# Placement of the GpSimd low-half computation of the second layer's convolution weights relative to the per-image pipeline

A Trainium2 kernel in raw Bass, reviewed for correctness before it was run.

## The reference

~~~python
import numpy as np
import jax
import jax.numpy as jnp
def _softmax(x, axis=-1):
    return jax.nn.softmax(x, axis=axis)
def _gelu(x):
    return jax.nn.gelu(x, approximate=True)
def _silu(x):
    return jax.nn.silu(x)
def _sigmoid(x):
    return jax.nn.sigmoid(x)
def _layernorm(x, axis=-1, eps=1e-5):
    m = jnp.mean(x, axis=axis, keepdims=True)
    v = jnp.var(x, axis=axis, keepdims=True)
    return (x - m) / jnp.sqrt(v + eps)
def _scatter_add(tgt, idx, src, axis=0):
    return tgt.at[idx].add(src)
def _segment_sum(src, seg, n):
    return jax.ops.segment_sum(src, seg, n)
kernel_name = 'mk_conv_preact_d2_conv_nchw512_6dc32e'
def setup_inputs(seed: int = 0):
    np.random.seed(seed)
    _w = jnp.asarray
    def _rec_inputs():
        import jax
        import jax.numpy as jnp
        _gk = jax.random.key(seed)
        x = -9.26e-05 + 0.9999 * jax.random.normal(jax.random.fold_in(_gk, 1), (32, 512, 48, 48), jnp.float32)
        return x
    x = _rec_inputs()
    def _L0_conv_setup():
        import jax, jax.numpy as jnp
        import numpy as np
        K = 3
        M = 4
        key = jax.random.key(seed)
        ks = jax.random.split(key, 10)
        N, C, H, W = (32, 512, 48, 48)
        Cm = C // M
        P = 512
        sc = 0.05
        x = jax.random.normal(ks[0], (N, C, H, W), jnp.float32)
        Wc = jax.random.normal(ks[1], (Cm, C), jnp.float32) * sc
        bc = jax.random.normal(ks[2], (Cm,), jnp.float32) * sc
        Wkk = jax.random.normal(ks[3], (K * K,), jnp.float32) * sc
        bkk = jax.random.normal(ks[4], (K * K,), jnp.float32) * sc
        Wck = jax.random.normal(ks[5], (Cm, 2), jnp.float32) * sc
        bck = jax.random.normal(ks[6], (Cm,), jnp.float32) * sc
        b_ad = jax.random.normal(ks[7], (Cm,), jnp.float32) * sc
        Wf = jax.random.normal(ks[8], (P, Cm), jnp.float32) * sc
        bf = jax.random.normal(ks[9], (P,), jnp.float32) * sc
        return {'x': x, 'Wc': Wc, 'bc': bc, 'Wkk': Wkk, 'bkk': bkk, 'Wck': Wck, 'bck': bck, 'b_ad': b_ad, 'Wf': Wf, 'bf': bf}
    _L0_conv_all = _L0_conv_setup()
    _L0_conv_in = {k: v for k, v in _L0_conv_all.items() if k in ('Wc', 'bc', 'Wkk', 'bkk', 'Wck', 'bck', 'b_ad', 'Wf', 'bf', )}
    del _L0_conv_all
    def _L1_conv_setup():
        import jax, jax.numpy as jnp
        import numpy as np
        key = jax.random.key(seed)
        k1, k2 = jax.random.split(key)
        B, Cin, Cout, K, H, W = (32, 16, 16, 3, 256, 256)
        x = jax.random.normal(k1, (1, B * Cin, H, W), dtype=jnp.float32)
        kernels = jax.random.normal(k2, (B * Cout, Cin, K, K), dtype=jnp.float32)
        return {'x': x, 'kernels': kernels, 'batch_size': B}
    _L1_conv_all = _L1_conv_setup()
    _L1_conv_in = {k: v for k, v in _L1_conv_all.items() if k in ('kernels', )}
    del _L1_conv_all
    return {
        "x": x,
        "L0_conv_Wc": _L0_conv_in["Wc"],
        "L0_conv_bc": _L0_conv_in["bc"],
        "L0_conv_Wkk": _L0_conv_in["Wkk"],
        "L0_conv_bkk": _L0_conv_in["bkk"],
        "L0_conv_Wck": _L0_conv_in["Wck"],
        "L0_conv_bck": _L0_conv_in["bck"],
        "L0_conv_b_ad": _L0_conv_in["b_ad"],
        "L0_conv_Wf": _L0_conv_in["Wf"],
        "L0_conv_bf": _L0_conv_in["bf"],
        "L1_conv_kernels": _L1_conv_in["kernels"],
    }
def reference(x, L0_conv_Wc, L0_conv_bc, L0_conv_Wkk, L0_conv_bkk, L0_conv_Wck, L0_conv_bck, L0_conv_b_ad, L0_conv_Wf, L0_conv_bf, L1_conv_kernels):
    import jax
    import jax.numpy as jnp
    def _L0_conv_ref(x, Wc, bc, Wkk, bkk, Wck, bck, b_ad, Wf, bf):
        import jax, jax.numpy as jnp
        import numpy as np
        K = 3
        M = 4
        N, C, H, W = x.shape
        Cm = Wc.shape[0]
        k = K
        pad = (k - 1) // 2
        f = jax.nn.relu(jnp.einsum('oc,nchw->nohw', Wc, x) + bc[None, :, None, None])
        gk1 = jax.nn.relu(jnp.mean(x, axis=(2, 3)) @ Wc.T + bc)
        g_kern = (gk1[:, :, None] * Wkk[None, None, :] + bkk[None, None, :]).reshape(N, Cm, k, k)
        xm = x.reshape(N, C, k, H // k, k, W // k).max(axis=(3, 5))
        sk = jax.nn.relu(jnp.einsum('oc,nckl->nokl', Wc, xm) + bc[None, :, None, None])
        gs = jnp.stack([g_kern, sk], axis=2)
        dynW = jax.nn.relu(jnp.einsum('oj,ncjkl->nockl', Wck, gs) + bck[None, :, None, None, None])
        def conv_one(fn, wn):
            return jax.lax.conv_general_dilated(fn[None], wn, window_strides=(1, 1), padding=[(pad, pad), (pad, pad)])[0]
        y = jax.vmap(conv_one)(f, dynW) + b_ad[None, :, None, None]
        out = jnp.einsum('oc,nchw->nohw', Wf, y) + bf[None, :, None, None]
        return out
    def _L1_conv_ref(x, kernels, batch_size):
        import jax, jax.numpy as jnp
        import numpy as np
        return jax.lax.conv_general_dilated(x, kernels, window_strides=(1, 1), padding='SAME', dimension_numbers=('NCHW', 'OIHW', 'NCHW'), feature_group_count=batch_size)
    def _gn(v, G=32, eps=1e-5):
        B_, C_, H_, W_ = v.shape
        g = v.reshape(B_, G, C_ // G, H_, W_)
        m = jnp.mean(g, axis=(2, 3, 4), keepdims=True)
        s = jnp.var(g, axis=(2, 3, 4), keepdims=True)
        return ((g - m) / jnp.sqrt(s + eps)).reshape(v.shape)
    def _ln_c(v, eps=1e-6):
        m = jnp.mean(v, axis=1, keepdims=True)
        s = jnp.var(v, axis=1, keepdims=True)
        return (v - m) / jnp.sqrt(s + eps)
    def _ln_t(v, eps=1e-5):
        m = jnp.mean(v, axis=-1, keepdims=True)
        s = jnp.var(v, axis=-1, keepdims=True)
        return (v - m) / jnp.sqrt(s + eps)
    def _to_tokens(v):
        B_, C_, H_, W_ = v.shape
        return v.reshape(B_, C_, H_ * W_).transpose(0, 2, 1)
    def _from_tokens(t, like):
        B_, C_, H_, W_ = like.shape
        return t.transpose(0, 2, 1).reshape(B_, C_, H_, W_)
    x = x + _L0_conv_ref(_gn(x), L0_conv_Wc, L0_conv_bc, L0_conv_Wkk, L0_conv_bkk, L0_conv_Wck, L0_conv_bck, L0_conv_b_ad, L0_conv_Wf, L0_conv_bf)
    x = x + _L1_conv_ref(_gn(x), L1_conv_kernels, 32)
    return x
_drawn_inputs = setup_inputs
def setup_inputs(seed=0):
    import zlib
    import numpy as np
    out = dict(_drawn_inputs(seed))
    spreads = {}
    factors = {'L0_conv_bc': 8.0,
     'L0_conv_Wkk': 64.0,
     'L0_conv_bkk': 27.782,
     'L0_conv_b_ad': 44.279,
     'L0_conv_bf': 24.515}
    for name, (base, spread) in spreads.items():
        noise = np.random.default_rng([zlib.crc32(name.encode()), seed]).standard_normal(out[name].shape)
        drawn = base * np.exp(spread * noise) if base else spread * noise
        out[name] = jnp.asarray(drawn.astype(out[name].dtype))
    for name, factor in factors.items():
        out[name] = (out[name] * factor).astype(out[name].dtype)
    return out
~~~

## The kernel before

This version deadlocked:

~~~text
DeadlockException: Deadlock detected!
simulate(): machine quiescent with 71 timeline(s) still parked — deadlock:
  core 0 I-1501: parked on SemWait { wait: SyncWait { sync_type: semaphore, id: 147, ant_name: Some("dyn_g"), wait_mode: sem_ge_imm, wait_value: Some(1), wait_reg: None }, receive_overhead_ns: 8 }
  core 0 I-1503: parked on DeviceAcquire { device: Engine { engine: Activation, component: WAIT_STAGE }, role: OTHER, parts: DeviceParts { mask: 65535, mode: 0 } }
  core 0 I-1505: parked on DeviceAcquire { device: Engine { engine: Activation, component: WAIT_STAGE }, role: OTHER, parts: DeviceParts { mask: 65535, mode: 0 } }
  core 0 I-1507: parked on DeviceAcquire { device: Engine { engine: Activation, component: WAIT_STAGE }, role: OTHER, parts: DeviceParts { mask: 65535, mode: 0 } }
  core 0 I-1509: parked on DeviceAcquire { device: Engine { engine: Activation, component: WAIT_STAGE }, role: OTHER, parts: DeviceParts { mask: 65535, mode: 0 } }
  core 0 I-1511: parked on DeviceAcquire { device: Engine { engine: Activation, component: WAIT_STAGE }, role: OTHER, parts: DeviceParts { mask: 65535, mode: 0 } }
  core 0 I-1513: parked on DeviceAcquire { device: Engine { engine: Activation, component: WAIT_STAGE }, role: OTHER, parts: DeviceParts { mask: 65535, mode: 0 } }
  core 0 I-1515: parked on DeviceAcquire { device: Engine { engine: Activation, component: WAIT_STAGE }, role: OTHER, parts: DeviceParts { mask: 65535, mode: 0 } }
[cut]
~~~

Parts that the change does not touch are left out, as marked.

~~~python
from contextlib import ExitStack
import concourse.bass as bass
from concourse import mybir
F32 = mybir.dt.float32
F32R = mybir.dt.float32r
F16 = mybir.dt.float16
ALU = mybir.AluOpType
ACT = mybir.ActivationFunctionType
AX = mybir.AxisListType
P = 128
N, C, H, W = 32, 512, 48, 48
Q = C // P
PX = H * W
CM = 128
TAPS = 9
GC = 16
GQ = P // GC
G = C // GC
OR_ = 6
IR = OR_ + 2
NB = H // OR_
M6 = OR_ * GC
BW = NB * W
ROW = 512
AT = 64
TILES = [(0, 10), (10, 10), (20, 10), (30, 10), (40, 8)]
NT = len(TILES)
MAXW = 480
EPS = 1e-5
XSCALE = 256.0
WSCALE = 8192.0
XS_RING, HL_RING, U_RING = 5, 4, 2
C_BANKS = 3
X_SLOTS = 7
X1_SLOTS = 1
T_SLOTS = 3
T_SLOT = [0, 1, 2, 0]
UNITS = NT * Q
CUNITS = Q * OR_
PAIRS = G // 2
PER_CHUNK = PAIRS // Q
EARLY = {1: (0, 1), 2: (2, 3)}
WROWS = 16
NW = H // WROWS
WM = W // 2
WN = WROWS * WM
FREQ = 4
FREQ_ORDER = (2, 3, 0, 1)
B_BANK = [0, 1, 2, 3, 4, 5, 6, 0, 2, 3, 4, 5]
PER_B = NW * FREQ
POOL_TILES = 2
POOL_Y = 2
EARLY_GROUPS = 4
AHEAD = XS_RING
C_AT = {0: 0, 4: 1, 8: 2, 11: 3}
CELL = 16
BANDS = H // CELL
BAND = CELL * W
HALF = BAND // 2
SQUARE_AFTER = {6: 0, 14: 1, 22: 2}
ROOT_AFTER = 23
GATES_AFTER = 29
MOMENTS_AT = {0: (2, 0), 1: (2, 1), 2: (3, 0), 3: (3, 1), 4: (0, 0), 5: (0, 1)}
MAXIMA_AT = {7: 2, 9: 3, 10: 0}
PREP_MEANS_AT = 6
GROUP_MEAN_AFTER = 7
PREP_VARIANCES_AT = 8
GROUP_VARIANCE_AFTER = 9
PREP_SCALED_AT = 10
CENTRED_AT = 11
KERNEL_INPUTS_AFTER = 12
KERNELS_AFTER = 13
X1_SUMS_AT = 12
X_HIGH_AFTER = {27: (0, 1), 30: (2, 3), 31: (4,)}
X_LOW_AT = {13: (0, 1), 14: (2, 3), 15: (4,)}
GATES = 2 * TAPS
def x_slot(c, odd):
    return c if c < 1 else c + 3 * odd
def partition_of(p):
    return GC * {0: 6, 7: 7}.get(p, p - 1)
CONSTS = 8
K_PARTS = 3
T_DMAS = 3
def build(nc, x, wct, bc, kks_in, wrow_in, b_ad, wft, bf, kt, out):
    x_d = x.rearrange("n (q p) h w -> n q p (h w)", q=Q)
    scratch = nc.dram_tensor("x1_rows", (N, Q, OR_, P, ROW), F32, kind="Internal").ap()
# ... lines 87 to 89 left out
    with ExitStack() as ctx:
        def sb(name, shape, dt=F32):
            return ctx.enter_context(nc.sbuf_tensor(name, shape, dt))
        def sb_twice(name, shape):
            with nc.sbuf_tensor(name + "_sums", shape, F32) as plain:
                pass
            return plain, sb(name, shape, F32R)
        def bank(name):
            return ctx.enter_context(nc.psum_tensor(name, [P, 512], F32))
        def sem(name):
            return ctx.enter_context(nc.semaphore(name))
# ... lines 101 to 139 left out
        pac = ctx.enter_context(nc.psum_tensor("pac", [P, C_BANKS, 512], F32))
        pb = ctx.enter_context(nc.psum_tensor("pb", [P, 2, 512], F32))
        pd = ctx.enter_context(nc.psum_tensor("pd", [P, 2, 512], F32))
# ... lines 143 to 148 left out
        k_scaled = sem("k_scaled")
        k_hi = sem("k_hi")
        k_lo = sem("k_lo")
        kmax_all = sem("kmax_all")
        kmax_part = sem("kmax_part")
# ... lines 154 to 210 left out
        t_in = [sem(f"t_in{c}") for c in range(Q)]
        stored = [sem(f"stored{c}") for c in range(Q)]
        def f32(ap):
            return ap.bitcast(F32)
        dyn_acc = pac[:, :, 0:3 * CM]
        vh_flat = vh_sums[:, :, :, :].rearrange("p r k m -> p (r k m)")
        vl_flat = vl_sums[:, :, :, :].rearrange("p r k m -> p (r k m)")
        un_flat = un[:, :, :, :].rearrange("p a b w -> p (a b w)")
        x1b = vh_flat[:, 0:OR_ * BW].rearrange("p (a k m) -> p a k m", a=1, k=OR_)
        junk = vh_flat[:, OR_ * BW:2 * OR_ * BW]
        wcs = vl_flat[:, 0:C].rearrange("p (q m) -> p q m", q=Q)
        wrow = vl_flat[:, C:C + TAPS * CM]
        wc = vl_flat[:, C + TAPS * CM:2 * C + TAPS * CM].rearrange("p (q m) -> p q m", q=Q)
        middle = vl_flat[:, 2 * C + TAPS * CM:2 * C + (TAPS + 3) * CM].rearrange("p (d m) -> p d m", d=3)
        mrow = un_flat[:, 400:400 + Q * W].rearrange("p (q w) -> p q w", q=Q)
        bc_rows = x1b[:, 0, 0, 0:2 * CM].rearrange("p (a m) -> p a m", a=2)
        wf_once = vl_flat[:, 0:C]
        xb = big[:, 0:X_SLOTS * PX].rearrange("p (s m) -> p s m", m=PX)
        tb = big[:, X_SLOTS * PX:].rearrange("p (a j b w) -> p a j b w", a=T_SLOTS, j=GQ, w=W)
        stage_flat = big[:, X_SLOTS * PX + T_SLOTS * GQ * BW - G * M6 * 3:]
        stage = stage_flat.rearrange("p (g m) -> p g m", m=M6)
        kh_flat = k_h[:, :, :, :].rearrange("p g t m -> p (g t m)")
        kl_flat = k_l[:, :, :, :].rearrange("p g t m -> p (g t m)")
        kt_once = un_flat[:, 0:kt.shape[0] * kt.shape[1] * kt.shape[2] // P]
        kt_flat = kt.rearrange("c g m -> (c g m)").rearrange("(p m) -> p m", p=P)
        def kernel_part(i):
            m = GQ * BW
            b = (2, 0, 1)[i]
            return stage_flat[:, b * m:(b + 1) * m], kh_flat[:, b * m:(b + 1) * m], kl_flat[:, b * m:(b + 1) * m]
        def t_slot(c):
            return tb[:, T_SLOT[c], :, :, :]
        def xs_at(half, i, m):
            lo = i % XS_RING * MAXW
            return xs[:, half, lo:lo + m]
        cent = xs_sums[:, 0, PX:PX + Q * GATES].rearrange("p (q g) -> p q g", q=Q)
        def bst_of(c):
            at = PX + c % 2 * 2 * BANDS * 6
            return xs_sums[:, c // 2, at:at + 2 * BANDS * 6].rearrange("p (b s) -> p b s", s=6)
        def y_rows(half, k):
            return xs[:, half, 0:PX].rearrange("p (b k w) -> p k b w", k=OR_, w=W)[:, k]
        def f_tile(t):
            nr = TILES[t][1]
            at = H - 8
            home = un_flat if t == NT - 1 else (vh_flat, vl_flat)[t % 2][:, at * FREQ * WM:]
            return home[:, 0:nr * (W + 2)].rearrange("p (r w) -> p r w", w=W + 2)
        def v_tile(v, t):
            r0, nr = TILES[t]
            return v[:, r0:r0 + nr, :, :]
        def b_bank(i):
            k = B_BANK[i]
            home = pd[:, k] if k < 2 else pac[:, k - 2] if k < 5 else pb[:, k - 5]
            return home[:, 0:WN]
        def y_tile(half, t):
            return xs[:, half, t * WROWS * W:(t + 1) * WROWS * W]
        def y_sum(t):
            return xs_sums[:, 1, t * WROWS * W:(t + 1) * WROWS * W]
        def y_columns(t, odd):
            return y_sum(t).rearrange("p (m two) -> p m two", two=2)[:, :, odd]
        def pair_banks(p):
            return pb if p % 2 else pd
        def reached(eng, semaphore, value):
            if not isinstance(value, int) or value > 0:
                eng.wait_ge(semaphore, value)
        def images(eng, step):
            step(0, 0, d=False)
            step(1, 1)
            with nc.Fori(2, N - 2, 2, engines=[eng.engine], hint_back_edge=True) as n:
                step(n, 0)
                step(n + 1, 1)
            step(N - 2, 0)
            step(N - 1, 1, more=False)
        block = ctx.enter_context(nc.Block())
        @block.sync
        def _(sp):
            def load_x(n, odd, c):
                if isinstance(n, int) and n == 1 and c:
                    sp.wait_ge(max_done, Q)
                sp.dma_start(xb[:, x_slot(c, odd), :], x_d[n, c]).then_inc(x_in[c], 16)
            def load_w(n):
                sp.dma_start(wrow[0:GATES + 1, :], wrow_in).then_inc(w_in, 16)
                sp.dma_start(wc, wct).then_inc(w_in, 16)
            def write_x1(n, c):
                dst, made = sc_w[n, c, :, :, AT:AT + BW], n * CUNITS + (c + 1) * OR_
                sp.wait_ge(x1_done, made)
                sp.dma_start(dst, x1b[:, c % X1_SLOTS]).then_inc(x1_out[c], 16)
            def write_means(n):
                behind, ahead = sc_m[n, 0, :, :, AT + BW:AT + BW + W], sc_m[n, OR_ - 1, :, :, AT - W:AT]
                sp.wait_ge(mrow_done, n + 1)
                sp.dma_start(behind, mrow).then_inc(behind_out, 16)
                sp.dma_start(ahead, mrow).then_inc(ahead_out, 16)
            def load_t(n, c):
                written = (n + 1) * 16
                above, below = partition_of(0), partition_of(IR - 1)
                dst = t_slot(c).rearrange("p j b w -> p j (b w)")
                whole = sc_k[n, c, :, :, AT:AT + BW]
                over = sc_k[n, c, M6 - GC:M6, :, AT - W:AT - W + BW]
                under = sc_k[n, c, 0:GC, :, AT + W:AT + W + BW]
                sp.wait_ge(x1_out[c], written)
                if c == 0:
                    sp.wait_ge(behind_out, written)
                    sp.wait_ge(ahead_out, written)
                if T_SLOT[c] in T_SLOT[:c]:
                    sp.wait_ge(stored[T_SLOT.index(T_SLOT[c])], written)
                else:
                    sp.wait_ge(stored[Q - 1 if c == 0 else c], written)
                sp.dma_start(dst[0:M6], whole).then_inc(t_in[c], 16)
                sp.dma_start(dst[above:above + GC], over).then_inc(t_in[c], 16)
                sp.dma_start(dst[below:below + GC], under).then_inc(t_in[c], 16)
            def store(n, c):
                dst, made = out[n, c], n * PAIRS + (c + 1) * PER_CHUNK
                sp.wait_ge(out_done, made)
                sp.dma_start(dst, t_slot(c)[0:M6].rearrange("p j b w -> p (j b w)")).then_inc(stored[c], 16)
            def step(n, odd, d=True, more=True):
                if more:
                    load_x(n + 1, 1 - odd, 1)
                if not isinstance(n, int) or n >= 2:
                    store(n - 2, Q - 1)
                if d:
                    if isinstance(n, int) and n == 1:
                        sp.wait_ge(k_lo, K_PARTS)
                    write_means(n - 1)
                    load_t(n - 1, 0)
                if more:
                    load_x(n + 1, 1 - odd, 2)
                if d:
                    load_t(n - 1, 1)
                if more:
                    load_x(n + 1, 1 - odd, 3)
                if d:
                    load_t(n - 1, 2)
                if more:
                    sp.wait_ge(b_mm, (n + 1) * PER_B)
                    load_w(n + 1)
                write_x1(n, 0)
                if more:
                    load_x(n + 1, 1 - odd, 0)
                if d:
                    store(n - 1, 0)
                write_x1(n, 1)
                if d:
                    load_t(n - 1, Q - 1)
                    store(n - 1, 1)
                write_x1(n, 2)
                if d:
                    store(n - 1, 2)
                write_x1(n, 3)
            for c in range(Q):
                sp.dma_start(xb[:, x_slot(c, 0), :], x_d[0, c]).then_inc(x_in[c], 16)
            sp.wait_ge(vec_const, 1)
            for dst, src in ((wf_once, wft), (kks[0:GATES, :], kks_in),
                             (gates[32:33, :], bc.rearrange("(a p) -> a p", a=1)),
                             (badc[:, 0:1], b_ad.rearrange("(p a) -> p a", a=1)), (bfc[:, :], bf),
                             (bc_rows[0:1, 0, :], bc.rearrange("(a p) -> a p", a=1)),
                             (bc_rows[32:33, 0, :], bc.rearrange("(a p) -> a p", a=1)), (kt_once, kt_flat)):
                sp.dma_start(dst, src).then_inc(const_in, 16)
            load_w(0)
            sp.wait_ge(bands_zero, 1)
            for p in range(IR):
                lo, hi = max(0, p - 2), min(OR_ - 1, p)
                k, at = partition_of(p), 2 - p + lo
                sp.dma_start(stage[k:k + GC, :, lo * GC:(hi + 1) * GC],
                             kt[:, :, at * GC:(at + hi - lo + 1) * GC]).then_inc(kt_in, 16)
            images(sp, step)
            store(N - 2, Q - 1)
            write_means(N - 1)
            for c in range(Q - 1):
                load_t(N - 1, c)
            store(N - 1, 0)
            load_t(N - 1, Q - 1)
            for c in range(1, Q):
                store(N - 1, c)
            for c in range(Q):
                sp.wait_ge(stored[c], (N + 1 if c else N) * 16)
        @block.gpsimd
        def _(pool):
            pool.memset(stage, 0.0).then_inc(bands_zero, 1)
            for c in range(1, Q):
                pool.memset(token[:, c:c + 1], 0.0).then_inc(stored[c], 16)
            pool.memset(ind[:, :, :], 1.0).then_inc(pool_const, 1)
            for n, sign in enumerate((1, -1)):
                pool.wait_ge(pool_const, n + 1)
                pool.affine_select(out=ind[:, :, :], in_=ind[:, :, :], compare_op=ALU.is_ge, fill=0.0, base=0,
                                   pattern=[[-sign * GQ, GC], [-sign, GQ]], channel_multiplier=sign).then_inc(pool_const, 1)
            pool.wait_ge(kmax_part, 1)
            pool.partition_all_reduce(kout[:, 1:2], kout[:, 0:1], P, bass.bass_isa.ReduceOp.max).then_inc(kmax_all, 1)
            for i in range(K_PARTS):
                pool.wait_ge(k_hi, i + 1)
                scaled, high, low = kernel_part(i)
                pool.tensor_tensor(low, scaled, high, ALU.subtract).then_inc(k_lo, 1)
            def d_groups(n, groups):
                for g in groups:
                    pool.wait_ge(hl_hi, n * G + g + 1)
                    pool.tensor_tensor(hl[:, g % HL_RING, 1, :, 1:W + 1], un[:, g % U_RING], hl[:, g % HL_RING, 0, :, 1:W + 1],
                                       ALU.subtract).then_inc(hl_lo, 1)
            def dyn_sums(n):
                first, mid = dynl_sums[:, :, 0:2, :], dynl_sums[:, :, 2:4, :]
                pool.wait_ge(dyn_f, n + 1)
                pool.tensor_tensor(mid[:, :, 0, :], first[:, :, 0, :], first[:, :, 1, :], ALU.add).then_inc(dyn_sum, 1)
                pool.wait_ge(dyn_sum, n + 1)
                pool.tensor_tensor(mid[:, :, 1, :], mid[:, :, 0, :], middle, ALU.subtract)
                pool.tensor_tensor(mid[:, :, 0, :], mid[:, :, 0, :], middle, ALU.add).then_inc(dyn_g, 1)
            def v_sums(n, t):
                nr = TILES[t][1]
                f, v = f_tile(t), v_tile(vl_sums, t)
                if t == 0:
                    reached(pool, sq_done, n * Q)
                some = ones[:, 0:2 * nr].rearrange("p (r two) -> p r two", two=2)
                pool.tensor_tensor(f[:, :, 0:W + 2:W + 1], some, some, ALU.subtract).then_inc(pad_done, 1)
                pool.wait_ge(pad_done, n * NT + t + 1)
                pool.wait_ge(f_done, n * NT + t + 1)
                if t == 0:
                    pool.wait_ge(dyn_done, n + 1)
                pool.tensor_tensor(v[:, :, 0:2, :].rearrange("p r k m -> p r m k"), f[:, :, 2:W + 2].rearrange("p r (m k) -> p r m k", k=2),
                                   f[:, :, 0:W].rearrange("p r (m k) -> p r m k", k=2), ALU.subtract)
                even, odd = (f[:, :, 1 + i:1 + i + W - 1:2] for i in range(2))
                pool.tensor_tensor(v[:, :, 2, :], odd, even, ALU.add)
                pool.tensor_tensor(v[:, :, 3, :], odd, even, ALU.subtract).then_inc(v_done, 1)
            def v_low(n, t):
                pool.wait_ge(v_hi, n * NT + t + 1)
                pool.tensor_tensor(v_tile(vl, t), v_tile(vl_sums, t), f32(v_tile(vh, t)), ALU.subtract).then_inc(v_lo_pool, 1)
            def y_low(n, t):
                pool.wait_ge(y_hi, n * NW + t + 1)
                pool.tensor_tensor(y_tile(1, t), y_sum(t), f32(y_tile(0, t)), ALU.subtract).then_inc(y_lo_pool, 1)
            def step(n, odd, d=True, more=True):
                for t in range(NT):
                    v_sums(n, t)
                    if 1 <= t <= POOL_TILES:
                        v_low(n, t - 1)
                for t in range(POOL_Y):
                    y_low(n, t)
                    if d:
                        d_groups(n - 1, EARLY[t + 1])
                if d:
                    d_groups(n - 1, range(EARLY_GROUPS, G))
                if more:
                    dyn_sums(n + 1)
            dyn_sums(0)
            images(pool, step)
            d_groups(N - 1, range(G))
        @block.scalar
        def _(act):
            def d_groups(n, groups):
                for g in groups:
                    if g % GQ == 0:
                        act.wait_ge(t_in[g // GQ], (n + 1) * 16 * T_DMAS)
                    if g == 0:
                        act.wait_ge(st_done, n + 1)
                    reached(act, hl_lo, n * G + g - U_RING + 1)
                    act.activation(un[:, g % U_RING], t_slot(g // GQ)[:, g % GQ], ACT.Identity,
                                   bias=b_t[:, g:g + 1], scale=s_t[:, g:g + 1]).then_inc(u_done, 1)
                    act.wait_ge(u_done, n * G + g + 1)
                    reached(act, d_mm, n * G + g - HL_RING + 1)
                    act.activation(hl[:, g % HL_RING, 0, :, 1:W + 1], un[:, g % U_RING], ACT.Copy).then_inc(hl_hi, 1)
            def x_high(n, odd, i):
                t, c = divmod(i, Q)
                r0, nr = TILES[t]
                if i == 0:
                    act.wait_ge(negm_done, n + 1)
                    reached(act, c_mm, n * CUNITS)
                if i >= XS_RING:
                    act.wait_ge(a_mm, n * UNITS + i - XS_RING + 1)
                act.activation(xs_at(0, i, nr * W), xb[:, x_slot(c, odd), r0 * W:(r0 + nr) * W], ACT.Identity,
                               bias=negm[:, c:c + 1]).then_inc(xs_hi, 1)
            def f_relu(n, t):
                r0, nr = TILES[t]
                act.wait_ge(a_mm, n * UNITS + Q * (t + 1))
                if t == NT - 1:
                    reached(act, hl_lo, (n - 1) * G)
                elif t >= 2:
                    act.wait_ge(v_done, n * NT + t - 1)
                act.activation(f_tile(t)[:, :, 1:W + 1], pac[:, t % 2, 0:nr * W].rearrange("p (r w) -> p r w", w=W),
                               ACT.Relu).then_inc(f_done, 1)
            def v_high(n, t):
                act.wait_ge(v_done, n * NT + t + 1)
                if t == 0:
                    reached(act, x1_out[Q - 1], n * 16)
                act.activation(v_tile(vh, t), v_tile(vl_sums, t), ACT.Copy).then_inc(v_hi, 1)
            def m2_out(n, t):
                act.wait_ge(b_mm, n * PER_B + t * FREQ + 2)
                act.activation(y_columns(t, 1), b_bank(t * FREQ + 1), ACT.Identity, bias=badc[:, 0:1],
                               scale=0.5).then_inc(m2_done, 1)
            def y_high(n, t):
                act.wait_ge(y_done, n * NW + t + 1)
                act.activation(y_tile(0, t), y_sum(t), ACT.Copy).then_inc(y_hi, 1)
            def square(n, c):
                act.wait_ge(x1_done, n * CUNITS + (c + 1) * OR_)
                if c == 0:
                    reached(act, var_done, n)
                act.activation(cen[:, c:c + 1], sums[:, c, 0:1], ACT.Copy, scale=-1.0 / BW).then_inc(cen_done, 1)
                act.wait_ge(cen_done, n * Q + c + 1)
                reached(act, sq_done, n * Q + c)
                act.activation(junk, x1b[:, c % X1_SLOTS].rearrange("p k m -> p (k m)"), ACT.Square,
                               bias=cen[:, c:c + 1], accum_out=m2[:, c:c + 1]).then_inc(sq_done, 1)
            def root_first(n):
                act.wait_ge(stat_mm, 3 * n + 2)
                act.activation(va[:, 3, :], ps[:, 8:8 + Q], ACT.Sqrt, bias=eps[:, 0:1]).then_inc(sd_done, 1)
            def root_second(n):
                act.wait_ge(stat_mm2, 2 * n + 2)
                act.activation(vt[:, 0, :], ps[:, 96:96 + G], ACT.Sqrt, bias=eps[:, 1:2],
                               scale=XSCALE ** -2).then_inc(sd2_done, 1)
            def gate_rows(n):
                act.wait_ge(stat_mm, 3 * n + 3)
                act.activation(gates[0:GATES, :], ps[0:GATES, 128:128 + CM], ACT.Relu).then_inc(gates_relu, 1)
                act.wait_ge(gates_relu, n + 1)
                act.activation(gates[0:GATES, :], gates[0:GATES, :], ACT.Identity, bias=kks[0:GATES, 1:2],
                               scale=kks[0:GATES, 0:1]).then_inc(gates_done, 1)
            def dyn_relu(n):
                act.wait_ge(dyn_mm, n + 1)
                act.activation(dynl_sums[:, :, 0:2, :], dyn_acc[:, :, 0:2 * CM].rearrange("p d (k m) -> p d k m", k=2), ACT.Relu)
                act.activation(middle, dyn_acc[:, :, 2 * CM:3 * CM], ACT.Relu).then_inc(dyn_f, 1)
            def dyn_high(n):
                act.wait_ge(dyn_g, n + 1)
                act.activation(dynh[:, :, :, :], dynl_sums[:, :, :, :], ACT.Copy).then_inc(dyn_hi, 1)
            def kernels(i):
                if i == 0:
                    act.wait_ge(kt_in, IR * 16)
                    act.wait_ge(vec_const, 2)
                scaled, high, _ = kernel_part(i)
                act.activation(scaled, scaled, ACT.Copy, scale=kout[:, 0:1]).then_inc(k_scaled, 1)
                act.wait_ge(k_scaled, i + 1)
                act.activation(high, scaled, ACT.Copy).then_inc(k_hi, 1)
            def step(n, odd, d=True, more=True):
                for t in range(NT):
                    for i in range(t * Q, (t + 1) * Q):
                        if i >= AHEAD:
                            x_high(n, odd, i)
                    if t:
                        f_relu(n, t - 1)
                    if 2 <= t < NT:
                        v_high(n, t - 2)
                f_relu(n, NT - 1)
                v_high(n, NT - 3)
                if d:
                    root_second(n - 1)
                v_high(n, NT - 2)
                m2_out(n, 0)
                v_high(n, NT - 1)
                if not d:
                    kernels(0)
                y_high(n, 0)
                for t in range(1, NW):
                    if d:
                        d_groups(n - 1, EARLY[t])
                    m2_out(n, t)
                    if not d:
                        kernels(t)
                    y_high(n, t)
                for g in range(EARLY_GROUPS, G):
                    if d:
                        d_groups(n - 1, [g])
                    if g in SQUARE_AFTER:
                        square(n, SQUARE_AFTER[g])
                    if g == ROOT_AFTER and more:
                        root_first(n + 1)
                    if g == GATES_AFTER and more:
                        gate_rows(n + 1)
                    for i in X_HIGH_AFTER.get(g, ()) if more else ():
                        x_high(n + 1, 1 - odd, i)
                if more:
                    dyn_relu(n + 1)
                square(n, Q - 1)
                if more:
                    dyn_high(n + 1)
            act.wait_ge(vec_const, 1)
            root_first(0)
            act.wait_ge(const_in, CONSTS * 16)
            gate_rows(0)
            for i in range(AHEAD):
                x_high(0, 0, i)
            dyn_relu(0)
            dyn_high(0)
            images(act, step)
            root_second(N - 1)
            d_groups(N - 1, range(G))
        @block.vector
        def _(vec):
            def chain(semaphore, n, per_image):
                count = [0]
                def go(ins):
                    count[0] += 1
                    assert count[0] <= per_image
                    ins.then_inc(semaphore, 1)
                    vec.wait_ge(semaphore, n * per_image + count[0])
                return go
            go_const = chain(dve_const, 0, 5)
            def memsets():
                vec.memset(hl[:, :, :, :, :], 0.0)
                vec.memset(f32(onesr[:, :]), 1.0)
                vec.memset(ones[:, :], 1.0 / GC)
                vec.memset(gates[:, :], 1.0)
                vec.memset(f32(bmat[:, :]), 0.0)
                vec.memset(eps[:, 0:1], EPS)
                vec.memset(eps[:, 1:2], EPS / XSCALE ** 2).then_inc(vec_const, 1)
            def groups():
                vec.wait_ge(pool_const, 3)
                vec.tensor_reduce(ind8[:, :], ind[:, :, :].rearrange("p c j -> p j c"), AX.X, ALU.add).then_inc(group_const, 1)
                vec.wait_ge(group_const, 1)
                vec.tensor_scalar(ind[:, :, :], ind8[:, :].unsqueeze(1).to_broadcast([P, GC, GQ]), 1.0 / GC, None,
                                  ALU.mult).then_inc(group_const, 1)
            def kernel_maximum():
                vec.wait_ge(const_in, CONSTS * 16)
                vec.tensor_reduce(kout[:, 0:1], kt_once, AX.X, ALU.max, apply_absolute_value=True).then_inc(kmax_part, 1)
            def constants():
                vec.wait_ge(vec_const, 1)
                vec.tensor_scalar(badc[:, 1:2], badc[:, 0:1], 2.0, None, ALU.mult)
                vec.tensor_copy(bmat[0:1, :], bc_rows[0:1, 0, :])
                vec.tensor_copy(bmat[32:33, :], bc_rows[32:33, 0, :])
                go_const(vec.tensor_copy(wfh[:, :], wf_once))
                vec.tensor_tensor(wfl[:, :], wf_once, f32(wfh[:, :]), ALU.subtract)
                go_const(vec.tensor_tensor(bc_rows[32:33, 1, :], bc_rows[32:33, 0, :], f32(bmat[32:33, :]), ALU.subtract))
                go_const(vec.tensor_copy(bmat[32:33, :], bc_rows[32:33, 1, :]))
                vec.wait_ge(kmax_all, 1)
                go_const(vec.tensor_scalar(kout[:, 3:4], kout[:, 1:2], 1e-30, 1.0 / WSCALE, ALU.max, ALU.mult))
                go_const(vec.reciprocal(kout[:, 0:1], kout[:, 3:4]))
                vec.tensor_scalar(kout[:, 2:3], kout[:, 3:4], 1.0 / XSCALE, None, ALU.mult).then_inc(vec_const, 1)
            def inverse_root(out_, sd, half_v, go):
                go(vec.reciprocal(out_, sd))
                go(vec.tensor_tensor(sd, out_, out_, ALU.mult))
                go(vec.tensor_tensor(sd, sd, half_v, ALU.mult))
                return vec.scalar_tensor_tensor(out=out_, in0=sd, scalar=1.5, in1=out_, op0=ALU.add, op1=ALU.mult)
# ... lines 631 to 642 left out
            PREP_LINKS = 8
# ... lines 644 to 662 left out
            def prep_scaled(n, step):
# ... lines 664 to 673 left out
                elif step == 1:
                    vec.wait_ge(dve_prep, PREP_LINKS * n + 7)
                    vec.wait_ge(w_in, 32 * (n + 1))
                    vec.tensor_tensor(wcs, wc, va[:, 5, :].unsqueeze(2).to_broadcast([P, Q, CM]),
                                      ALU.mult).then_inc(stat_ready, 1)
                else:
                    vec.wait_ge(stat_ready, 3 * (n + 1))
                    vec.tensor_copy(wch[:, :, :], wcs).then_inc(dve_prep, 1)
                    vec.wait_ge(dve_prep, PREP_LINKS * (n + 1))
                    vec.tensor_tensor(wcl[:, :, :], wcs, f32(wch[:, :, :]), ALU.subtract).then_inc(wc_done, 1)
            def dyn_low(n):
                vec.wait_ge(dyn_hi, n + 1)
                vec.tensor_tensor(dynl[:, :, :, :], dynl_sums[:, :, :, :], f32(dynh[:, :, :, :]), ALU.subtract).then_inc(dyn_done, 1)
            STAT_LINKS = 11
            def x1_means(n):
# ... lines 689 to 699 left out
            def x1_group_means(n):
                vec.tensor_tensor(vb[:, 1, :], ps[:, 32:32 + Q], nmean[:, :], ALU.subtract).then_inc(dve_stat, 1)
                vec.wait_ge(dve_stat, STAT_LINKS * n + 2)
                vec.tensor_tensor(vb[:, 2, :], vb[:, 1, :], vb[:, 1, :], ALU.mult).then_inc(dve_stat, 1)
                vec.wait_ge(cen_done, (n + 1) * Q)
                vec.tensor_tensor(vb[:, 3, :], cen[:, :], nmean[:, :], ALU.subtract).then_inc(dve_stat, 1)
                vec.wait_ge(dve_stat, STAT_LINKS * n + 4)
                vec.tensor_tensor(vb[:, 3, :], vb[:, 3, :], vb[:, 3, :], ALU.mult).then_inc(dve_stat, 1)
                vec.wait_ge(dve_stat, STAT_LINKS * n + 5)
                vec.tensor_tensor(vb[:, 2, :], vb[:, 2, :], vb[:, 3, :], ALU.subtract).then_inc(dve_stat, 1)
            def x1_variances(n):
                vec.wait_ge(sq_done, (n + 1) * Q)
# ... lines 712 to 719 left out
            SCALE_STEPS = 6
            def x1_scales(n, step):
# ... lines 722 to 734 left out
                elif step == 4:
                    vec.scalar_tensor_tensor(out=s_t[:, :], in0=vt[:, 0, :], scalar=1.5, in1=s_t[:, :], op0=ALU.add,
                                             op1=ALU.mult).then_inc(dve_stat, 1)
                else:
                    vec.tensor_tensor(b_t[:, :], ps[:, 64:64 + G], s_t[:, :], ALU.mult).then_inc(st_done, 1)
            def x_low(n, odd, i):
# ... lines 741 to 743 left out
                vec.scalar_tensor_tensor(out=xs_at(1, i, nr * W), in0=xb[:, x_slot(c, odd), r0 * W:(r0 + nr) * W],
                                         scalar=negm[:, c:c + 1], in1=f32(xs_at(0, i, nr * W)),
                                         op0=ALU.add, op1=ALU.subtract).then_inc(xs_lo, 1)
            def v_low(n, t):
                vec.wait_ge(v_hi, n * NT + t + 1)
                vec.tensor_tensor(v_tile(vl, t), v_tile(vl_sums, t), f32(v_tile(vh, t)), ALU.subtract).then_inc(v_lo_dve, 1)
            def y_sums(n, t):
                vec.wait_ge(m2_done, n * NW + t + 1)
                vec.scalar_tensor_tensor(out=y_columns(t, 0), in0=b_bank(t * FREQ), scalar=0.5, in1=y_columns(t, 1),
                                         op0=ALU.mult, op1=ALU.add)
                vec.scalar_tensor_tensor(out=y_columns(t, 1), in0=b_bank(t * FREQ), scalar=0.5, in1=y_columns(t, 1),
                                         op0=ALU.mult, op1=ALU.subtract).then_inc(eo_done, 1)
            def y_rest(n, t):
                vec.wait_ge(eo_done, n * NW + t + 1)
# ... lines 758 to 763 left out
            def y_low(n, t):
                vec.wait_ge(y_hi, n * NW + t + 1)
                vec.tensor_tensor(y_tile(1, t), y_sum(t), f32(y_tile(0, t)), ALU.subtract).then_inc(y_lo_dve, 1)
            def residual(n, odd, u):
                c, k = divmod(u, OR_)
                if k == 0:
                    if c == 0:
                        reached(vec, x1_out[Q - 1], n * 16)
                    else:
                        vec.wait_ge(x1_out[c - 1], (n + 1) * 16)
                    reached(vec, sq_done, n * Q + c)
# ... lines 775 to 863 left out
        def _(pe):
# ... lines 865 to 880 left out
            def b_tile(n, t):
                r0 = t * WROWS
                if t == 0:
                    pe.wait_ge(v_lo_pool, POOL_TILES * (n + 1))
                else:
                    pe.wait_ge(v_lo_dve, (NT - POOL_TILES) * n + t + 1)
                for j, k in enumerate(FREQ_ORDER):
# ... lines 888 to 890 left out
                    if i == 7 or i == 10:
                        pe.wait_ge(eo_done, n * NW + (1 if i == 7 else 2))
                    if i == 8:
                        pe.wait_ge(y_done, n * NW + 1)
# ... lines 895 to 946 left out
            def step(n, odd, d=True, more=True):
# ... lines 948 to 959 left out
                for r in range(PAIRS):
                    if r < 2:
                        pe.wait_ge(y_done, n * NW + 2 + r)
                    if d:
                        if isinstance(n, int) and n == 1 and r == 0:
                            pe.wait_ge(k_lo, K_PARTS)
                        d_pair(n - 1, r)
                    if r in C_AT:
# ... lines 968 to 992 left out
INPUTS = ["x", "wct", "bc", "kks", "wrow", "b_ad", "wft", "bf", "kt"]
def kernel(x, L0_conv_Wc, L0_conv_bc, L0_conv_Wkk, L0_conv_bkk, L0_conv_Wck, L0_conv_bck, L0_conv_b_ad, L0_conv_Wf,
# ... lines 995 to 1022 left out
    for name in INPUTS:
        a = np.ascontiguousarray(laid_out[name])
        arrays[name] = a
        aps[name] = nc.dram_tensor(name, a.shape, mybir.dt.from_np(a.dtype), kind="ExternalInput").ap()
    out = nc.dram_tensor("out", (N, Q, M6, GQ * BW), F32, kind="ExternalOutput").ap()
# ... lines 1028 to 1032 left out
~~~

## The change

The second layer's weights are scaled and split into a high and a low half in three parts. ScalarE makes the scaled and high parts between the output tiles of image 0, and GpSimd subtracts to get the low parts. The change moves GpSimd's share out of its prologue into its own step for image 0, after its `y_low` work and before `dyn_sums` for image 1. Both engines then reach the weight preparation at matching places, and the halves are ready before image 1 starts the second convolution.

~~~diff
--- before.py
+++ after.py
@@ -392,12 +392,13 @@
                 pool.affine_select(out=ind[:, :, :], in_=ind[:, :, :], compare_op=ALU.is_ge, fill=0.0, base=0,
                                    pattern=[[-sign * GQ, GC], [-sign, GQ]], channel_multiplier=sign).then_inc(pool_const, 1)
             pool.wait_ge(kmax_part, 1)
             pool.partition_all_reduce(kout[:, 1:2], kout[:, 0:1], P, bass.bass_isa.ReduceOp.max).then_inc(kmax_all, 1)
-            for i in range(K_PARTS):
-                pool.wait_ge(k_hi, i + 1)
-                scaled, high, low = kernel_part(i)
-                pool.tensor_tensor(low, scaled, high, ALU.subtract).then_inc(k_lo, 1)
+            def kernels_low():
+                for i in range(K_PARTS):
+                    pool.wait_ge(k_hi, i + 1)
+                    scaled, high, low = kernel_part(i)
+                    pool.tensor_tensor(low, scaled, high, ALU.subtract).then_inc(k_lo, 1)
             def d_groups(n, groups):
                 for g in groups:
                     pool.wait_ge(hl_hi, n * G + g + 1)
                     pool.tensor_tensor(hl[:, g % HL_RING, 1, :, 1:W + 1], un[:, g % U_RING], hl[:, g % HL_RING, 0, :, 1:W + 1],
@@ -441,8 +442,10 @@
                     if d:
                         d_groups(n - 1, EARLY[t + 1])
                 if d:
                     d_groups(n - 1, range(EARLY_GROUPS, G))
+                else:
+                    kernels_low()
                 if more:
                     dyn_sums(n + 1)
             dyn_sums(0)
             images(pool, step)
~~~

## The check

The check is the build for the chip, then a run in the instruction-level simulator with its race detector on. The run must end, and the outputs must be finite and agree with the reference within bounds. The ways it can end:

A. it passes
B. a data race: two accesses to the same memory (SBUF, PSUM or DRAM) that nothing orders, a PSUM bank conflict among them
C. a semaphore race: a wait that different increments can meet, or an increment or clear that is not ordered with a wait and can change what the wait sees
D. deadlock or hang: instructions wait on each other for ever, whether the build finds the cycle, the simulator stops, or the run times out
E. NaN or inf turns up in an output or on the way
F. wrong values: finite, but they differ from the reference by more than the check allows
G. a read of memory that was never written or still holds another tile's data, or an access out of bounds
H. the build refuses the kernel: no space, an operand or instruction that the hardware rules do not allow, or a check of the builder such as low-precision accumulation
I. the chip stops the program with an error

## The review, before the run

**The old cycle.** Pool waited on `k_hi` before `dyn_sums(0)`. ScalarE produces `k_hi` only in `kernels(i)` inside `step(0)`, after `dyn_high(0)`, whose `act.wait_ge(dyn_g, n + 1)` needs `dyn_sums(0)`. That agrees with the report of I-1501 parked on `dyn_g`. Pool now goes from `partition_all_reduce` straight to `dyn_sums(0)`, so this cycle is cut.

**A new cycle in image 0.** Pool now runs five `v_sums`, two `v_low`, `y_low(0,0)`, `y_low(0,1)`, `kernels_low`, then `dyn_sums(1)`.
- ScalarE runs `kernels(0)`, `y_high(0)`, `m2_out(1)`, `kernels(1)`, `y_high(1)`, `m2_out(2)`, `kernels(2)`, `y_high(2)`.
- Pool's `y_low(0,0)` needs `y_hi` 1, which follows `kernels(0)`. That needs only `kt_in` 128 (eight DMAs of 16) and `vec_const` 2.
- `constants` raises `vec_const` to 2 after `kmax_all`, which Pool posts before it blocks on anything in the image pipeline.
- `k_hi` 3 follows `m2_out(0,2)`, which needs `b_mm` 10. The last B tile needs `v_lo_dve` 3, `eo_done` 2 and `y_done` 1. None of these needs Pool beyond its `v_sums` and its two `v_low`, all earlier in its stream.
- `dyn_high(1)` is ScalarE's last item in step 0, after all three `kernels`. Pool's `dyn_sums(1)` comes after `kernels_low`, so the two agree.

**Counts.** `NW` is 3, so `kernels(0)` plus `kernels(t)` for t = 1, 2 gives three `k_hi`, and `K_PARTS` is 3. Only `step(0, 0, d=False)` takes the `else`. It lies outside the `Fori`, so `k_lo` ends at exactly 3. SP and PE wait for 3 when `n == 1`, a static call.

**Staging memory.** `stage_flat` has 32·96·3 = 9216 elements, exactly the three T slots of 3072. It therefore stays live until late in step 0.
- Its first overwriter is `load_t(0, 0)` in SP's step 1, behind `sp.wait_ge(k_lo, K_PARTS)`.
- No `load_t` or `store` runs in step 0, and X slots end at `X_SLOTS * PX`, below the stage.
- Write order is memset, `bands_zero`, DMA, `kt_in`, ScalarE, `k_hi`, Pool. The three parts are disjoint.
- PE reads `k_h` and `k_l` behind its own `k_lo` wait, and `k_hi` is ordered through Pool.

**Orderings the old prologue might have supplied.** ScalarE now writes `un_flat` in `f_relu(0, 4)` before it waits for `vec_const` 2, while `kt_once` occupies `un_flat[:, 0:576]`.
- VectorE's read posts `kmax_part`. Pool waits on it before `dyn_sums(0)`, and ScalarE waits on `dyn_g`, so the write is ordered.
- Pool's pad write to the same region follows its own `kmax_part` wait.
- `kout[:, 0:1]` is replaced only after `kmax_all`, and ScalarE reads it after `vec_const` 2.
- `bc_rows` and `wf_once` share memory with `vh_sums` and `vl_sums`. Pool's first `v_sums` waits for `dyn_done`, and `v_high` waits for `v_done`. That is safe if VectorE runs `constants` before `dyn_low(0)`. It must also do so before `wcs` overwrites `wf_once`, because both are `vl_flat[:, 0:C]`.

**Semaphores.** `stored[1..3]` start at 16 from the token memsets, and the `(n + 1) * 16` waits account for that. `load_x(1, ...)` for chunks 1 to 3 waits for `max_done`, so two loads on one `x_in` do not mix their increments.

**Shapes and numerics.** Operands and arithmetic of the moved subtraction are unchanged. Every partition of `stage` is zeroed before the bands are loaded, so it reads nothing unwritten. The moved code allocates nothing new.

**Least trust.** The VectorE prologue order is not shown: `kernel_maximum` and `constants` must precede `dyn_low(0)`. The old run got ScalarE as far as `dyn_g`, so `dyn_mm` for image 0 was done. With `constants` ahead of the `wcs` write, that shows `kmax_all` had passed. On ScalarE, VectorE and GpSimd, everything after image 0's prologue is unexercised by the previous run.

A 0.75, B 0.07, C 0.02, D 0.07, E 0.01, F 0.04, G 0.02, H 0.01, I 0.01
Forecast: A

## The result

The version failed with a data race.

~~~text
RaceCondition: Single-core race (core 0)
WRITE(vh) without proper synchronization with prior op WRITE(vh) which is Activation instruction #33, but this WRITE is only synchronized with Activation instructions through #31.
Prior Instruction I-1547 : ACT Activation wait:S[v_done]>=3 out=[dt.float32r@vh_set+1920:[[4608, 128], [1, 960]]] in=[dt.float32@vl_sums_set+1920:[[4608, 128], [1, 960]], 0, 1, 0] func=ActivationFunctionType.Copy  update:S[v_hi]++1
Current Instruction I-1551 : ACT Activation wait:S[v_done]>=3 out=[dt.float32r@vh_set+1920:[[4608, 128], [1, 960]]] in=[dt.float32@vl_sums_set+1920:[[4608, 128], [1, 960]], 0, 1, 0] func=ActivationFunctionType.Copy  update:S[v_hi]++1
~~~

## The repair

A later version passed the same check. Against the failing version:

~~~diff
--- before.py
+++ after.py
@@ -471,18 +471,20 @@
                     act.wait_ge(negm_done, n + 1)
                     reached(act, c_mm, n * CUNITS)
                 if i >= XS_RING:
                     act.wait_ge(a_mm, n * UNITS + i - XS_RING + 1)
                 act.activation(xs_at(0, i, nr * W), xb[:, x_slot(c, odd), r0 * W:(r0 + nr) * W], ACT.Identity,
                                bias=negm[:, c:c + 1]).then_inc(xs_hi, 1)
             def f_relu(n, t):
                 r0, nr = TILES[t]
                 act.wait_ge(a_mm, n * UNITS + Q * (t + 1))
+                if t == 0:
+                    reached(act, sq_done, n * Q)
                 if t == NT - 1:
                     reached(act, hl_lo, (n - 1) * G)
                 elif t >= 2:
                     act.wait_ge(v_done, n * NT + t - 1)
                 act.activation(f_tile(t)[:, :, 1:W + 1], pac[:, t % 2, 0:nr * W].rearrange("p (r w) -> p r w", w=W),
                                ACT.Relu).then_inc(f_done, 1)
             def v_high(n, t):
                 act.wait_ge(v_done, n * NT + t + 1)
                 if t == 0:
@@ -536,19 +538,18 @@
                 for t in range(NT):
                     for i in range(t * Q, (t + 1) * Q):
                         if i >= AHEAD:
                             x_high(n, odd, i)
                     if t:
                         f_relu(n, t - 1)
                     if 2 <= t < NT:
                         v_high(n, t - 2)
                 f_relu(n, NT - 1)
-                v_high(n, NT - 3)
                 if d:
                     root_second(n - 1)
                 v_high(n, NT - 2)
                 m2_out(n, 0)
                 v_high(n, NT - 1)
                 if not d:
                     kernels(0)
                 y_high(n, 0)
                 for t in range(1, NW):
~~~

## Which parts matter

Each of these was run through the same check:

- only the part of the repair at lines 480 to 480 (from `if t == NT - 1:`) of the failing version: failed with a data race, as before
- only the part of the repair at lines 545 to 545 (from `v_high(n, NT - 3)`) of the failing version: failed with a data race ("RaceCondition: Single-core race (core 0) / WRITE(vh_sums) without proper synchronization with prior op WRITE(vh_sums) which is Activation instruction #66, but this WRITE is only synchronized with Activation instructions through #65. / Prior Instruction I-1611 : ACT Activation wait:S[sq_done]>=3 out=[dt.float32@vh_sums_set+2304:[[4608, 128], [1, 2304]], dt.float32@m2_set+3:[[4, 128], [1, 1]]] in=[dt.float32@vh_sums_set:[[4608, 128], [1, 2304]], dt.float32@cen_set+3:[[4, 128], [1, 1]], 1, 0] func=ActivationFunctionType.Square  update:S[sq_done]++1")

## Why

**The fault.** ScalarE issues `v_high` for tile 2 twice in every image. In its `step`, the loop `for t in range(NT):` contains `if 2 <= t < NT:` and `v_high(n, t - 2)`. With `NT` = 5 this gives tiles 0, 1 and 2 at t = 2, 3 and 4. After `f_relu(n, NT - 1)` comes `v_high(n, NT - 3)`, which is again tile 2.

The tool's two instructions match this. Tile 2 is `(20, 10)`, so its offset is 20·4·24 = 1920 and its length 10·96 = 960, as in `vh_set+1920` with `[1, 960]`. Both wait for `v_done` at 3, which is 0·5 + 2 + 1 for image 0.

**The instruction numbers.** Counting ScalarE's instructions from 1:
- The prologue has 11: `root_first(0)`, two in `gate_rows(0)`, five `x_high`, two in `dyn_relu(0)`, one in `dyn_high(0)`.
- Step 0 continues with `x_high` 5–7, `f_relu(0, 0)`, `x_high` 8–11, `f_relu(0, 1)`, `v_high(0, 0)`, `x_high` 12–15, `f_relu(0, 2)`, `v_high(0, 1)`, `x_high` 16–19, `f_relu(0, 3)`, `v_high(0, 2)`.
- The last `x_high` is #31, `f_relu(0, 3)` is #32 and the first `v_high(0, 2)` is #33. `f_relu(0, 4)` is #34 and the duplicate is #35.

`f_relu(0, 4)` waits for `a_mm` at 20, which fits "only synchronized with Activation instructions through #31". PE's side of `a_mm` is left out above, so that link is inferred. The duplicate's own `v_done` wait says nothing about #33, so the two writes to `vh` are unordered.

**A further effect, from the code, not run.** The duplicate also raises `v_hi`, to six per image, while both `v_low` functions wait for `n * NT + t + 1`.
- In image 0 the duplicate makes `v_hi` 4, which meets VectorE's wait for tile 3 before `v_high(0, 3)`.
- In image 1 the wait for tile 0 is 6, already met when image 0 ends.
- From image 5 on, 5n + 5 ≤ 6n, so all five waits are met before the image begins.

**The repair.** Deleting `v_high(n, NT - 3)` removes the reported race. It is a cure: tile 2 is still written once, in the loop, and `v_hi` returns to five per image. The part run with only this deletion no longer gives that message.

That run fails on a second, independent race. `square` writes `junk`, which is `vh_flat` 2304 to 4607. `f_tile(0)` is `vh_flat` 3840 to 4339. Pool's pad write there waits on `sq_done`, but ScalarE's `f_relu` did not.

The prior instruction is #66 in that run, writing `m2_set+3`. Counting on without the duplicate makes `square(0, 3)` #65 (the `cen` copy, awaited through `cen_done`) and #66 (the `Square`). The current instruction is not printed; `f_relu(1, 0)` fits the overlap and the line added.

The added `reached(act, sq_done, n * Q)` at `t == 0` waits for the last `Square` of the preceding image. It orders the writes, so it is a cure too. Run alone, it failed as before. Both parts are needed to pass.

**Unrelated lines.** Moving `kernels_low` did not cause either race. The duplicate is in the earlier version as well, which deadlocked. The repair leaves the move in place and passes.

The evidence does not settle whether the extra `v_hi` increments would have been reported separately, since the check stopped at the first race.

## On a chip

The repeated write stores the same values again only if tile 2 of `vl_sums` has not changed when it is read. By then the first `v_high(n, 2)` has let `v_low(n, 2)` start, and `sb_twice` appears to put a `_sums` tensor and its plain twin in one place, since it frees the first before it allocates the second. If `vl_sums` and `vl` come from it (their definition is left out above), `v_low` overwrites the duplicate's source, and the duplicate could copy the low half into `vh`. The extra `v_hi` increment could do harm too: from the code, `v_low` could subtract a `vh` tile not yet rewritten for its image, giving wrong low halves without an error. No chip run is shown, and how likely the second race (`junk` against `f_tile(0)`) is to bite on silicon is not shown either.

## The review in hindsight

The review forecast a pass and gave a data race 0.07. It joined ScalarE's image 0 too late: "ScalarE runs `kernels(0)`, `y_high(0)`, `m2_out(1)`, `kernels(1)`, …". The tile loop and the `v_high` calls before that were never expanded, and their consistency was assumed.

Its "Counts" paragraph covers `k_hi` and `k_lo` only. Doing the same for `v_hi` would have shown it. The loop gives `v_high` tiles 0, 1, 2; `v_high(n, NT - 3)`, `v_high(n, NT - 2)` and `v_high(n, NT - 1)` give 2, 3, 4. That is six increments against waits counted in fives, all in printed code.

It also wrote "`v_high` waits for `v_done`" and used this to close an ordering with the prologue, without asking what orders two `v_high` calls.

The memory check for `vh_flat` and `vl_flat` stopped at `bc_rows` and `wf_once`. Comparing `junk` (2304 to 4607) with `f_tile(0)` (3840 to 4339) would have shown that `f_relu` lacks the `sq_done` wait that Pool's `v_sums` has.

It rightly closed the old deadlock and the move of `kernels_low`, which the passing version keeps. It also said that on ScalarE, VectorE and GpSimd everything after image 0's prologue was unexercised, but did not act on that for ScalarE's unchanged tile loop.

## What to carry to other kernels

When a deadlock is cleared, code behind it may run for the first time, so review the unchanged code there as if it were new. Write out every call a software-pipelined loop and its epilogue make, by tile index, and check that each tile appears once and that increments per trip equal the stride in the waits. Where one buffer has several aliases, compare their ranges in numbers. If one engine waits before writing a shared range, check that every other writer of it is ordered as well, including two writes by the same engine.
